# A change to a kernel

A Trainium2 kernel in raw Bass. Each change is traced through the code before it is run; then its result is given, and at the end why.

## The inputs

From the reference program:

~~~python
kernel_name = 'mk_conv_attn_hybrid_d2_conv_nhwc256_r4_432037'
~~~

The reference program's inputs, by name, type and shape:

~~~text
x: float32 [4, 16, 16, 64]
L0_conv_offset_w: float32 [3, 3, 64, 27]
L0_conv_offset_b: float32 [1, 1, 1, 27]
L0_conv_dcn_weight: float32 [64, 64, 3, 3]
L1_attn_w_qkv: float32 [768, 64]
L1_attn_w_out: float32 [64, 256]
L1_attn_b_out: float32 [64]
L1_attn_w1: float32 [256, 64]
L1_attn_wv: float32 [256, 64]
L1_attn_w2: float32 [64, 256]
L1_attn_ln1_g: float32 [64]
L1_attn_ln1_b: float32 [64]
L1_attn_ln2_g: float32 [64]
L1_attn_ln2_b: float32 [64]
L1_ffn_U_i: float32 [64, 64]
L1_ffn_V_i: float32 [64, 64]
L1_ffn_b_i: float32 [64]
L1_ffn_U_f: float32 [64, 64]
L1_ffn_V_f: float32 [64, 64]
L1_ffn_b_f: float32 [64]
L1_ffn_U_c: float32 [64, 64]
L1_ffn_V_c: float32 [64, 64]
L1_ffn_b_c: float32 [64]
L1_ffn_U_o: float32 [64, 64]
L1_ffn_V_o: float32 [64, 64]
L1_ffn_b_o: float32 [64]
~~~

## The kernel

This version passes the check below. Parts that the changes do not touch are left out, as marked.

~~~python
from contextlib import ExitStack
import numpy as np
import concourse.bass as bass
from concourse import mybir
F32 = mybir.dt.float32
BF16 = mybir.dt.bfloat16
ALU = mybir.AluOpType
ACT = mybir.ActivationFunctionType
AX = mybir.AxisListType
P = 128
B, SIDE, C = 4, 16, 64
N = SIDE * SIDE
TAPS = 9
OFFS = 3 * TAPS
OFFS2 = 2 * OFFS
ZC = TAPS * C // 2
HALVES = N // P
NHEADS, HD = 8, 32
HG = NHEADS * HD // P
HPG = NHEADS // HG
DFF = 256
FT = DFF // P
TT = 32
NT = N // TT
STEPS = TT
HC = C // 2
RING = 2 * STEPS
HATS_AT = 3
BATCH = 3
TOKENS_AT = (4, 7, 10)
CHANNELS_AT = (5, 8, 11)
KEYS_AT = (4, 7, 10)
VALUES_AT = (6, 9)
SLOTS = 2 * BATCH
TURNS = 3
UNIT_RING = 4
FIRST = -9
EXP_SHIFT = 20.0
HEADS = (11, 19)
FIRST_TILE_FROM = 18
PROJECT = 18
SUMMED = 21
WIDEN = 20
GELU = 20
PROJECTED = 19
GATED = 22
PRODUCT = 23
NARROW = 24
NARROWED = 26
STATS = (21, 26, 28)
AGGR = (22, 26, 29)
CENTRED = (24, 27)
SCALED = (25, 28, 30)
CELL_INPUT = 30
CELL_READY = 31
LEAD = 32
OUT_LAG = 2
GN_EPS = LN_EPS = 1e-5
COLS_LOAD = 4608
COLS_GROUPS = 4096
NS_STEP = 780
NS_FILL = 54
MOST = 3 * 512
COLS_EARLY = 512
NS_SCORES, NS_TURN, NS_WEIGH, NS_QUERIES = 570, 300, 320, 580
NS_PROJECT, NS_WIDEN, NS_NARROW, NS_INPUT, NS_PRELOAD, NS_STATES = 430, 545, 420, 140, 600, 210
K_ID, K_PAIR = 0, P
K_BASE = K_PAIR + P
K_GRID = K_BASE + HALVES * TAPS * 2
K_MASK = K_GRID + SIDE
K_END = K_MASK
CW_OW, CW_OB = 0, TAPS * OFFS2
CW_END = CW_OB + 1
AW_QKV, AW_OUT, AW_W1, AW_WV = 0, 768, 768 + HG * C, 768 + HG * C + DFF
AW_W2 = AW_WV + DFF
AW_BO = AW_W2 + FT * C
AW_END = AW_BO + 1
LW_V, LW_U, LW_END = 0, 3 * C, 6 * C
VEC_BO, VEC_G1, VEC_B1, VEC_G2, VEC_B2 = range(5)
def hybrid_kernel(nc, x_fm2, x_fm, conv_w, dcn_w, attn_w, lstm_w, vecs, consts, out):
    ctx = ExitStack()
    with ctx:
        def sb(name, shape, dt=F32):
            return ctx.enter_context(nc.sbuf_tensor(name, shape, dt))
        def bank(name):
            return ctx.enter_context(nc.psum_tensor(name, [P, 512], F32))
        def sem(name):
            return ctx.enter_context(nc.semaphore(name))
        X2 = sb("X2", [P, 2, N])
        X = sb("X", [C, B, N])
        CW = sb("CW", [P, CW_END])
        DW = sb("DW", [P, 2, TAPS * C])
        AW = sb("AW", [P, AW_END])
        LW = sb("LW", [C + 1, LW_END])
        VEC = sb("VEC", [P, 5, C])
        K = sb("K", [P, K_END])
# ... lines 97 to 100 left out
        OW = CW[:, CW_OW:CW_OB].rearrange("p (t o) -> p t o", t=TAPS)
        OB = CW[0:OFFS2, CW_OB:CW_OB + 1]
# ... lines 103 to 108 left out
        XN = sb("XN", [P, 2, SIDE + 2, SIDE + 2])
        XC = sb("XC", [P, 2, N])
        OM = sb("OM", [OFFS2, 2, N])
        POS = sb("POS", [P, 2, B, TAPS, HALVES])
        MK = sb("MK", [P, B, TAPS, HALVES])
        HAT = sb("HAT", [P, 2, B, TAPS, HALVES, SIDE])
        A = sb("A", [P, SLOTS, HALVES, N])
        AT = sb("AT", [P, SLOTS, 2, HALVES, P])
        Z = sb("Z", [P, 2, B, TAPS, C])
        T0F = sb("T0F", [C, B, N])
        T0 = sb("T0", [P, NT, C])
        st0 = sb("st0", [P, B, HALVES, 6])
        mv0 = sb("mv0", [P, B, HALVES, 2])
        rs0 = sb("rs0", [P, B, HALVES])
        T0T = sb("T0T", [P, B, HALVES, C])
        YT = sb("YT", [P, B, HALVES, 2, C])
        Y = sb("Y", [P, NT, C])
        YB = sb("YB", [P, NT, C])
        TB = sb("TB", [P, NT, C])
        YF = sb("YF", [P, B, N])
        KF = sb("KF", [P, HG, B, N])
        V = sb("V", [P, B, HALVES, NHEADS * HD])
        QS = sb("QS", [P, HG, B, TT])
        nmax = sb("nmax", [P, UNIT_RING])
        rinv = sb("rinv", [P, UNIT_RING])
        E = sb("E", [P, UNIT_RING, N])
        ET = sb("ET", [P, 2, HALVES, P])
        O = sb("O", [P, HG, TT, B])
        AY = sb("AY", [P, P])
        R1 = sb("R1", [P, C])
        R2 = sb("R2", [P, C])
        X1 = sb("X1", [P, C])
        GE = sb("GE", [P, FT, P])
        FF = sb("FF", [P, FT, P])
        st = sb("st", [P, 3, 6])
        mv = sb("mv", [P, 3, 2])
        rs = sb("rs", [P, 3, 1])
        half_neg = sb("half_neg", [P, NT])
        T1 = sb("T1", [P, NT, C])
        LN3 = sb("LN3", [P, C])
        XT = sb("XT", [C + 1, NT, TT, B])
        VW = sb("VW", [P, 3, C])
        UW = sb("UW", [C + 1, 3, C])
        H = sb("H", [P, RING, B])
        SU = sb("SU", [C, B, 3])
        TO = sb("TO", [C, B])
        OUT = sb("OUT", [P, 2, C])
        FB = sb("FB", [P, 512], BF16)
# ... lines 157 to 160 left out
        b_cv = banks[4:6]
        b_x, b_y, b_k = banks[3], banks[6], banks[7]
        b_c0, b_c1, b_cs, b_s0, b_s1, b_et, b_pv, b_t = banks
        b_cell = [b_c0, b_c1]
        b_s = [b_s0, b_s1]
        b_s_first = [b_s1, b_c1, b_et]
        b_et_first, b_pv_first, b_pv_last = b_cs, b_c0, b_et
        CS = b_cs[C:P, 0:3 * B].rearrange("p (b q) -> p b q", q=3)
        TC = b_cs[C:P, 3 * B:4 * B]
        GT = b_cs[0:C, 0:3 * B].rearrange("p (b q) -> p b q", q=3)
        ld_x, ld_x1, ld_cw, ld_dw, ld_aw, ld_lw, ld_k, ld_v, zeroed, fb_zero, cs_zero = (sem(n) for n in (
            "ld_x", "ld_x1", "ld_cw", "ld_dw", "ld_aw", "ld_lw", "ld_k", "ld_v", "zeroed", "fb_zero", "cs_zero"))
        v_link = sem("v_link")
        p_link = sem("p_link")
        gn_sent, gn_avg, gn_var, gn_rs, xn_done, xc_done = (sem(n) for n in (
            "gn_sent", "gn_avg", "gn_var", "gn_rs", "xn_done", "xc_done"))
        om_mm, om_low, om_sb, omt_done, mask_act, dist, hat_abs, hat_act = (sem(n) for n in (
            "om_mm", "om_low", "om_sb", "omt_done", "mask_act", "dist", "hat_abs", "hat_act"))
        z_mm, z_sb, a_done, at_mm, at_sb, cv_mm, t0f_done = (sem(n) for n in (
            "z_mm", "z_sb", "a_done", "at_mm", "at_sb", "cv_mm", "t0f_done"))
        t0_mm, t0_sb, ln0_st, ln0_mv, ln0_rs, y_done, yt_mm, yf_done = (sem(n) for n in (
            "t0_mm", "t0_sb", "ln0_st", "ln0_mv", "ln0_rs", "y_done", "yt_mm", "yf_done"))
        t0_moved, y_moved, e_first = sem("t0_moved"), sem("y_moved"), sem("e_first")
        k_mm, k_sb, v_mm, v_sb, yb_done = (sem(n) for n in ("k_mm", "k_sb", "v_mm", "v_sb", "yb_done"))
        q_mm, q_done, s_mm, s_max, e_done, e_inv, e_norm, et_mm, et_sb, pv_mm, o_done = (sem(n) for n in (
            "q_mm", "q_done", "s_mm", "s_max", "e_done", "e_inv", "e_norm", "et_mm", "et_sb", "pv_mm", "o_done"))
        yf_mm, o_early = sem("yf_mm"), sem("o_early")
        y_mm, r_done, ay_done, h_mm, ge_done, ff_done, ff_mm, t_mv, t_rs, t1_done, ln3_done, xt_mm, xt_done = (
            sem(n) for n in ("y_mm", "r_done", "ay_done", "h_mm", "ge_done", "ff_done", "ff_mm", "t_mv",
                             "t_rs", "t1_done", "ln3_done", "xt_mm", "xt_done"))
        centred, x1_done = sem("centred"), sem("x1_done")
        s_neg, gated = sem("s_neg"), sem("gated")
        st_done = sem("st_done")
        tp_link = sem("tp_link")
        lw_done, ig_mm, o_mm, gates, o_gate, u_done, cell, tanh_c, h_done = (sem(n) for n in (
            "lw_done", "ig_mm", "o_mm", "gates", "o_gate", "u_done", "cell", "tanh_c", "h_done"))
        out_mm, out_add, stored = (sem(n) for n in ("out_mm", "out_add", "stored"))
        block = ctx.enter_context(nc.Block())
        GROUPS = [(b, k) for b in range(B) for k in range(TAPS)]
        UNITS = [(hg, b) for hg in range(HG) for b in range(B)]
        NU = len(UNITS)
        LAST = NT * STEPS
        def start(m):
            return m * STEPS - LEAD
        def at(g):
            return [(m, g - start(m)) for m in range(NT) if (FIRST if m else FIRST_TILE_FROM) <= g - start(m) < LEAD]
        def leaving(g):
            m, o = divmod(g - OUT_LAG, STEPS)
            return m - 1 if o == 0 and 1 <= m <= NT else None
        SCORES_AT = [-3] + [2 * u - 1 for u in range(1, NU)]
        EXP_AT = [2 * u for u in range(NU)]
        SUM_AT = [2 * u + 1 for u in range(NU)]
        TURN_AT = [2 * u + 2 for u in range(NU)]
        TURNED_AT = [2 * u + 3 for u in range(NU)]
        WEIGH_AT = [2 * u + 4 for u in range(NU)]
        def queries_at(m):
            return -6 if m == 1 else -9
        EVERY = range(start(0) + FIRST_TILE_FROM, LAST + OUT_LAG + 2)
        def unit(m, u):
            return UNITS[u] if m else (u % HG, u // HG)
        def score_bank(m, u):
            return b_s[u % 2] if m else b_s_first[u % 3]
        def sum_of(m, u):
            return score_bank(m, u)[:, N:N + 1]
        def normalised_on_pool(n):
            return n if n <= NU - 2 else max(NU, n) - 2
        def queries_ready(m):
            return B + m
        def gate_out(m, gate, rows, cols):
            half, place = ((0, 0), (0, P), (C, 0))[gate]
            return b_cell[m % 2][half + rows.start:half + rows.stop, place + cols.start:place + cols.stop]
        @block.sync
        def _(sp):
# ... lines 234 to 238 left out
            for b in range(B):
                sp.wait_ge(t0_sb, b + 1)
                for q in range(P // TT):
                    sp.dma_start(T0[b:P:B, q::P // TT, :], T0T[TT * q:TT * (q + 1), b, :, :]).then_inc(t0_moved, 16)
                sp.wait_ge(y_done, b + 1)
                for q in range(P // TT):
                    sp.dma_start(Y[b:P:B, q::P // TT, :], YT[TT * q:TT * (q + 1), b, :, 0, :]).then_inc(y_moved, 16)
            for m in range(NT):
                sp.wait_ge(out_add, m + 1)
# ... lines 248 to 252 left out
        def _(pool):
            def link(ins, n=[0]):
                n[0] += 1
                ins.then_inc(p_link, 1)
                pool.wait_ge(p_link, n[0])
            nc.gpsimd.memset(XN[:], 0.0).then_inc(zeroed, 1)
# ... lines 259 to 264 left out
            pool.wait_ge(gn_var, 1)
            link(nc.gpsimd.tensor_scalar(gvar[:], gvar[:], GN_EPS, None, ALU.add))
            nc.gpsimd.tensor_tensor(grs[:, :, 0], gvar[:, :, 0], half_neg[:, 0:2], ALU.pow).then_inc(gn_rs, 1)
            pool.wait_ge(ld_lw, 16)
            for g, s in ((0, 0.5), (1, 1.0), (2, 0.5)):
                nc.gpsimd.tensor_scalar(VW[0:C, g, :], LW[0:C, LW_V + C * g:LW_V + C * (g + 1)], 0.5 * s, None,
                                        ALU.mult).then_inc(lw_done, 1)
                nc.gpsimd.tensor_scalar(UW[:, g, :], LW[:, LW_U + C * g:LW_U + C * (g + 1)], s, None,
                                        ALU.mult).then_inc(lw_done, 1)
            def first_root(b):
                pool.wait_ge(ln0_mv, b + 1)
                link(nc.gpsimd.tensor_scalar(rs0[:, b, :], mv0[:, b, :, 1], LN_EPS, None, ALU.add))
                nc.gpsimd.tensor_tensor(rs0[:, b, :], rs0[:, b, :], half_neg[:, 0:HALVES], ALU.pow).then_inc(ln0_rs, 1)
            def residuals():
                pool.wait_ge(ld_v, 16)
                pool.wait_ge(y_moved, 16 * B * P // TT)
                nc.gpsimd.tensor_tensor(YB[:], Y[:], VEC[:, VEC_BO:VEC_BO + 1, :].to_broadcast([P, NT, C]),
                                        ALU.add).then_inc(yb_done, 1)
                pool.wait_ge(t0_moved, 16 * B * P // TT)
                nc.gpsimd.tensor_tensor(TB[:], T0[:], VEC[:, VEC_B2:VEC_B2 + 1, :].to_broadcast([P, NT, C]),
                                        ALU.add).then_inc(yb_done, 1)
            def inverse_root(m, j):
                i = 3 * m + j + 1
                pool.wait_ge(t_mv, i)
                nc.gpsimd.tensor_scalar(rs[:, j, :], mv[:, j, 1:2], LN_EPS, None, ALU.add).then_inc(tp_link, 1)
                pool.wait_ge(tp_link, i)
                nc.gpsimd.tensor_tensor(rs[:, j, :], rs[:, j, :], half_neg[:, 0:1], ALU.pow).then_inc(t_rs, 1)
            def normalised(m, u):
                i = NU * m + u
                pool.wait_ge(e_inv, i + 1)
                r = i % UNIT_RING
                nc.gpsimd.tensor_scalar(E[:, r, :], E[:, r, :], rinv[:, r:r + 1], 1.0, ALU.mult, ALU.mult
                                        ).then_inc(e_norm, 1)
# ... lines 298 to 309 left out
        def _(pe):
            def fill(cols, idle):
                while cols >= 128:
                    n = min(cols, 512)
                    nc.tensor.matmul(idle[:, 0:n], FB[:, 0:P], FB[:, 0:n], start=True, stop=True)
                    cols -= n
# ... lines 316 to 319 left out
            nc.tensor.matmul(b_misc[:, 0:4], pair, gme[:].rearrange("p j s -> p (j s)"),
                             start=True, stop=True).then_inc(gn_avg, 1)
            fill(COLS_GROUPS, banks[7])
            pe.wait_ge(ld_cw, 16)
# ... lines 324 to 330 left out
            def z(i):
                b, pt = divmod(i, 2)
                if i >= 3:
                    pe.wait_ge(z_sb, 2 * (i - 2))
                for m in range(2):
                    nc.tensor.matmul(b_z[2 * (i % 3) + m][:, 0:ZC],
                                     XC[:, b // 2, P * pt:P * (pt + 1)], DW[:, b % 2, ZC * m:ZC * (m + 1)],
                                     start=True, stop=True).then_inc(z_mm, 1)
            pe.wait_ge(ld_dw, 16)
            pe.wait_ge(xc_done, 2)
# ... lines 341 to 364 left out
            def gather(g):
                b, k = GROUPS[g]
                pe.wait_ge(at_sb, g + 1)
                if k == 0 and b >= 2:
                    pe.wait_ge(t0f_done, 2 * (b - 1))
                for pt in range(2):
                    mm = nc.tensor.matmul(b_cv[b % 2][C * pt:C * (pt + 1), 0:N], Z[:, pt, b, k, :],
                                          AT[:, g % SLOTS, pt, :, :], start=(k == 0), stop=(k == TAPS - 1))
                mm.then_inc(cv_mm, 1)
            def tokens(b):
                pe.wait_ge(t0f_done, 2 * (b + 1))
                if b == 0:
                    pe.wait_ge(z_sb, 4 * B)
                else:
                    pe.wait_ge(yf_done, b)
                for h in range(HALVES):
                    mm = nc.tensor.transpose(b_x[:, C * h:C * (h + 1)], T0F[:, b, P * h:P * (h + 1)], ident[0:C, 0:C])
                mm.then_inc(t0_mm, 1)
            def channels(b):
                pe.wait_ge(y_done, b + 1)
                for h in range(HALVES):
                    mm = nc.tensor.transpose(b_x[:, P * h:P * (h + 1)], YT[:, b, h, :, :].rearrange("p d c -> p (d c)"),
                                             ident)
                mm.then_inc(yt_mm, 1)
            def keys_queries(b):
# ... lines 390 to 395 left out
                for hg in range(HG):
                    r = slice(C * hg, C * (hg + 1))
                    nc.tensor.matmul((b_y, b_k)[hg][:, 0:N], AW[r, AW_QKV + 256 + P * hg:AW_QKV + 256 + P * (hg + 1)],
                                     YF[r, b, :], start=True, stop=True).then_inc(k_mm, 1)
                for hg in range(HG):
                    if b == B - 1:
# ... lines 402 to 408 left out
            def values(b):
                pe.wait_ge(k_sb, 2 * (b + 1))
                pe.wait_ge(q_done, b + 1)
                for h in range(HALVES):
                    r = slice(C * h, C * (h + 1))
                    mm = nc.tensor.matmul((b_y, b_k)[h][:, 0:256], YF[r, b, P * h:P * (h + 1)],
                                          AW[r, AW_QKV + 512:AW_QKV + 768], start=True, stop=True)
                mm.then_inc(v_mm, 1)
            def queries(m):
                pe.wait_ge(et_sb, NU * m)
                pe.wait_ge(r_done, 2 * m - 1)
                for hg in range(HG):
                    mm = nc.tensor.matmul(b_et[:, P * hg:P * (hg + 1)], AW[0:C, AW_QKV + P * hg:AW_QKV + P * (hg + 1)],
                                          YF[0:C, :, TT * m:TT * (m + 1)], start=True, stop=True)
                mm.then_inc(q_mm, 1)
            def scores(m, u):
                hg, b = unit(m, u)
                i = NU * m + u
                if m == 0:
                    pe.wait_ge(k_sb, 2 * (b + 1))
                    pe.wait_ge(q_done, b + 1)
                elif u == 0:
                    pe.wait_ge(q_done, queries_ready(m))
                if i == 0:
                    pe.wait_ge(t0f_done, 2 * (B - 1))
# ... lines 434 to 445 left out
            def turn_probs(m, u):
                i = NU * m + u
                if m >= 1 and u == 0:
                    pe.wait_ge(q_done, queries_ready(m))
                elif i >= 1:
                    pe.wait_ge(et_sb, i)
# ... lines 452 to 538 left out
            def project(m, hg):
                pe.wait_ge(o_done, HG * m + hg + 1)
                mm = nc.tensor.matmul(b_et[:, 0:C], O[:, hg, :, :].rearrange("p t b -> p (t b)"),
                                      AW[:, AW_OUT + C * hg:AW_OUT + C * (hg + 1)], start=(hg == 0), stop=(hg == HG - 1),
                                      skip_group_check=True)
                if hg == HG - 1:
                    mm.then_inc(y_mm, 1)
            def widen(m, part):
                dst = (b_t, b_pv)[part]
                pe.wait_ge(ay_done, m + 1)
                for j in range(FT):
                    w = AW_W1 + P * (FT * part + j)
                    mm = nc.tensor.matmul(dst[:, P * j:P * (j + 1)], AW[:, w:w + P], AY[:], start=True, stop=True)
                mm.then_inc(h_mm, 1)
            def narrow(m):
                pe.wait_ge(ff_done, m + 1)
                for j in range(FT):
                    mm = nc.tensor.matmul(b_t[:, 0:C], FF[:, j, :], AW[:, AW_W2 + C * j:AW_W2 + C * (j + 1)],
                                          start=(j == 0), stop=(j == FT - 1))
                mm.then_inc(ff_mm, 1)
            def turn_input(m):
                pe.wait_ge(ln3_done, m + 1)
                nc.tensor.transpose(b_t[0:C, 0:P], LN3[:], ident).then_inc(xt_mm, 1)
            def turn_states(m):
                pe.wait_ge(h_done, STEPS * (m + 1))
                pe.wait_ge(xt_done, min(m + 2, NT))
                r = slice(STEPS * (m % 2), STEPS * (m % 2) + STEPS)
                nc.tensor.transpose(b_t[:, 0:C], H[0:C, r, :].rearrange("p s b -> p (s b)"), ident[0:C, 0:C]
                                    ).then_inc(out_mm, 1)
            def preload(m):
                pe.wait_ge(xt_done, m + 1)
                if m >= 2:
                    pe.wait_ge(gates, STEPS * (m - 1))
                    pe.wait_ge(o_gate, STEPS * (m - 1))
                else:
                    pe.wait_ge(lw_done, 6)
                    pe.wait_ge(zeroed, 7)
                for gate in range(3):
                    nc.tensor.matmul(gate_out(m, gate, slice(0, C), slice(0, P)), UW[:, gate, :],
                                     XT[:, m, :, :].rearrange("p s b -> p (s b)"), start=(gate != 1), stop=True,
                                     skip_group_check=True)
            def planned(g):
                ns = 0
                for m, o in at(g):
                    ns += NS_QUERIES * (o == queries_at(m)) + NS_SCORES * (o in SCORES_AT) + NS_WEIGH * (o in WEIGH_AT)
                    ns += NS_TURN * (o in TURN_AT) + NS_PROJECT * (o in (PROJECT, PROJECT + 1)) + NS_PROJECT // 2 * (o == PROJECT + 2)
                    ns += NS_WIDEN * (o in (WIDEN, WIDEN + 1)) + NS_NARROW * (o == NARROW)
                    ns += NS_INPUT * (o == CELL_INPUT) + NS_PRELOAD * (o == CELL_READY)
                return ns + NS_STATES * (leaving(g) is not None)
# ... lines 588 to 616 left out
            def gate_sums(m, s, gate):
                for r in (slice(0, HC), slice(HC, C)):
                    mm = nc.tensor.matmul(gate_out(m, gate, r, slice(B * s, B * (s + 1))), VW[0:C, gate, r],
                                          H[0:C, (STEPS * m + s - 1) % RING, :], start=False, stop=True,
                                          skip_group_check=True)
                return mm
            for g in EVERY:
                if 0 <= g < LAST:
# ... lines 625 to 629 left out
                    idle = b_cell[(m + 1) % 2]
                    cols = min(P * ((NS_STEP - planned(g)) // NS_FILL), MOST)
                    if g == LAST - 1:
                        cols = 0
# ... lines 634 to 639 left out
        def _(act):
            act.dma_start(K[:], consts).then_inc(ld_k, 16)
            act.dma_start(X[:], x_fm).then_inc(ld_x1, 16)
            act.dma_start(LW[:], lstm_w).then_inc(ld_lw, 16)
            nc.scalar.preload_act_table(ACT.Sigmoid)
            act.wait_ge(gn_rs, 1)
            act.wait_ge(xn_done, 2)
# ... lines 647 to 649 left out
            def z_out(i):
                b, pt = divmod(i, 2)
                for m in range(2):
                    act.wait_ge(z_mm, 2 * i + m + 1)
                    nc.scalar.copy(Z[:, pt, b, :, :].rearrange("p k f -> p (k f)")[:, ZC * m:ZC * (m + 1)],
                                   b_z[2 * (i % 3) + m][:, 0:ZC]).then_inc(z_sb, 1)
            act.wait_ge(om_mm, 1)
            for j in range(2):
                nc.scalar.activation(OM[:, j, :], b_om[0:OFFS2, N * j:N * (j + 1)], ACT.Identity, bias=OB
                                     ).then_inc(om_low, 1)
            z_out(0)
            act.wait_ge(omt_done, 1)
            for i in range(4):
                j, h = divmod(i, 2)
                src = b_omt[:, OFFS2 * i:OFFS2 * (i + 1)].rearrange("p (b o) -> p b o", b=2)[:, :, 18:27]
                nc.scalar.activation(MK[:, 2 * j:2 * j + 2, :, h], src, ACT.Tanh, scale=0.5).then_inc(mask_act, 1)
            def hats_abs(b):
                v = HAT[:, :, b, :, :, :].rearrange("p d k h v -> p d (k h v)")
                act.wait_ge(dist, b + 1)
                nc.scalar.activation(v, v, ACT.Abs).then_inc(hat_abs, 1)
            def hats_relu(b):
                v = HAT[:, :, b, :, :, :].rearrange("p d k h v -> p d (k h v)")
                act.wait_ge(hat_abs, b + 1)
                nc.scalar.activation(v, v, ACT.Relu, bias=1.0, scale=-1.0).then_inc(hat_act, 1)
            z_out(1)
            z_out(2)
# ... lines 676 to 679 left out
            def tokens_out(b):
                act.wait_ge(t0_mm, b + 1)
                act.wait_ge(ln0_st, b + 1)
                nc.scalar.copy(T0T[:, b, :, :].rearrange("p h c -> p (h c)"), b_x[:, 0:P]).then_inc(t0_sb, 1)
            def channels_out(b):
                act.wait_ge(yt_mm, b + 1)
                nc.scalar.copy(YF[:, b, :], b_x[:, 0:N]).then_inc(yf_done, 1)
            def keys_out(b):
                for hg in range(HG if b < B - 1 else 1):
                    act.wait_ge(k_mm, 2 * b + hg + 1)
                    if hg == 0 and b < B - 1:
                        act.wait_ge(q_done, b + 1)
                    nc.scalar.copy(KF[:, hg, b, :], (b_y, b_k)[hg][:, 0:N]).then_inc(k_sb, 1)
            def values_out(b):
                act.wait_ge(v_mm, b + 1)
                for h in range(HALVES if b < B - 2 else 1):
                    nc.scalar.copy(V[:, b, h, :], (b_y, b_k)[h][:, 0:256]).then_inc(v_sb, 1)
            def exponents(m, u):
                i = NU * m + u
                act.wait_ge(s_max, i + 1)
                if i >= UNIT_RING:
                    act.wait_ge(et_mm, i - UNIT_RING + 1)
                r = i % UNIT_RING
                nc.scalar.activation(E[:, r, :], score_bank(m, u)[:, 0:N], ACT.Sigmoid, bias=nmax[:, r:r + 1],
                                     accum_out=sum_of(m, u)).then_inc(e_done, 1)
            def turned(m, u):
                i = NU * m + u
                act.wait_ge(et_mm, i + 1)
                if i >= 2:
                    act.wait_ge(pv_mm, i - 1)
                nc.scalar.copy(ET[:, i % 2, :, :].rearrange("p h q -> p (h q)"), (b_et if m else b_et_first)[:, 0:N]
                               ).then_inc(et_sb, 1)
            for g, (b, k) in enumerate(GROUPS):
                if k == HATS_AT and b + 1 < B:
                    hats_abs(b + 1)
                if k == HATS_AT + 2 and b + 1 < B:
                    hats_relu(b + 1)
                act.wait_ge(at_mm, g + 1)
                if g >= SLOTS:
                    act.wait_ge(cv_mm, g - SLOTS + 1)
                nc.scalar.copy(AT[:, g % SLOTS, :, :, :].rearrange("p a h q -> p (a h q)"), b_at[g % TURNS][:]
                               ).then_inc(at_sb, 1)
                j = g // BATCH
                if g % BATCH == BATCH - 1:
                    if j in TOKENS_AT:
                        tokens_out(TOKENS_AT.index(j))
                    if j in CHANNELS_AT:
                        channels_out(CHANNELS_AT.index(j))
                    if j in VALUES_AT:
                        values_out(VALUES_AT.index(j))
                    if j - 1 in KEYS_AT[:-1]:
                        keys_out(KEYS_AT.index(j - 1))
            keys_out(2)
            tokens_out(3)
            exponents(0, 0)
            exponents(0, 1)
            values_out(2)
            channels_out(3)
            keys_out(3)
            exponents(0, 2)
            turned(0, 0)
            turned(0, 1)
            exponents(0, 3)
            values_out(3)
            turned(0, 2)
            for u in range(4, NU):
                exponents(0, u)
                turned(0, u - 1)
            turned(0, NU - 1)
            def queries_out(m):
                act.wait_ge(q_mm, B + m)
                act.wait_ge(s_mm, NU * m)
                nc.scalar.mul(QS[:].rearrange("p g b t -> p (g b t)"), b_et[:, 0:2 * P], HD ** -0.5).then_inc(q_done, 1)
            def gelu(m):
                act.wait_ge(h_mm, 2 * m + 1)
                ge = GE[:].rearrange("p j q -> p (j q)")
                nc.scalar.activation(ge, b_t[:, 0:FT * P], ACT.Erf, scale=2 ** -0.5).then_inc(ge_done, 1)
            act.wait_ge(zeroed, 7)
            for g in EVERY:
                if 0 <= g < LAST:
                    m, s = divmod(g, STEPS)
                    act.wait_ge(ig_mm, g + 1)
                    nc.scalar.activation(GT[:, :, 1:3].rearrange("p b g -> p g b"),
                                         b_cell[m % 2][0:C, 0:2 * P].rearrange("p (g s b) -> p g s b", g=2, b=B)[:, :, s, :],
                                         ACT.Tanh).then_inc(gates, 1)
                    act.wait_ge(o_mm, g + 1)
                    nc.scalar.activation(TO[:], gate_out(m, 2, slice(0, C), slice(B * s, B * (s + 1))), ACT.Tanh
                                         ).then_inc(o_gate, 1)
                    act.wait_ge(cell, g + 1)
                    nc.scalar.activation(TC, CS[:, :, 2], ACT.Tanh, scale=0.5).then_inc(tanh_c, 1)
                for m, o in at(g):
                    if m > 0 and o == queries_at(m) + 1:
                        queries_out(m)
                    if m > 0 and o in EXP_AT:
                        exponents(m, EXP_AT.index(o))
                    if m > 0 and o in TURNED_AT:
                        turned(m, TURNED_AT.index(o))
                    if o == PROJECTED:
                        act.wait_ge(yf_mm, m + 1)
                        nc.scalar.activation(AY[0:C, :], b_t[0:C, 0:P], ACT.Identity, bias=AW[0:C, AW_BO:AW_BO + 1]
                                             ).then_inc(ay_done, 1)
                    if o == GELU:
                        gelu(m)
        @block.vector
        def _(dve):
            def link(ins, n=[0]):
                n[0] += 1
                ins.then_inc(v_link, 1)
                dve.wait_ge(v_link, n[0])
            nc.vector.memset(FB[:], 0.0).then_inc(fb_zero, 1)
            dve.wait_ge(ld_x, 16)
            for j in range(2):
                ins = nc.vector.bn_stats(gstat[:, j, :], X2[:, j, :])
            link(ins)
            for j in range(2):
                ins = nc.vector.bn_aggr(gmv[:, j, :], gstat[:, j, :])
            link(ins)
            nc.vector.tensor_copy(gme[:, :, 0:1], gmv[:, :, 0:1]).then_inc(gn_sent, 1)
            link(nc.vector.tensor_tensor(gsq[:], gmv[:, :, 0:1], gmv[:, :, 0:1], ALU.mult))
            nc.vector.tensor_tensor(gme[:, :, 1:2], gsq[:], gmv[:, :, 1:2], ALU.add).then_inc(gn_sent, 1)
            dve.wait_ge(gn_avg, 1)
            link(nc.vector.tensor_copy(gmv[:].rearrange("p j s -> p (j s)"), b_misc[:, 0:4]))
            link(nc.vector.tensor_tensor(gsq[:], gmv[:, :, 0:1], gmv[:, :, 0:1], ALU.mult))
            nc.vector.tensor_tensor(gvar[:], gmv[:, :, 1:2], gsq[:], ALU.subtract).then_inc(gn_var, 1)
            dve.wait_ge(zeroed, 7)
            dve.wait_ge(gn_rs, 1)
            for j in range(2):
                nc.vector.tensor_scalar(XN[:, j, 1:SIDE + 1, 1:SIDE + 1],
                                        X2[:, j, :].rearrange("p (y x) -> p y x", y=SIDE),
                                        gmv[:, j, 0:1], grs[:, j, :], ALU.subtract, ALU.mult).then_inc(xn_done, 1)
            for j in range(2):
                dve.wait_ge(om_low, j + 1)
# ... lines 812 to 816 left out
            for i in range(4):
# ... lines 818 to 820 left out
                for bb in range(2):
                    ins = nc.vector.tensor_tensor(POS[:, :, 2 * j + bb, :, h].rearrange("p d k -> p k d"),
                                                  src[:, bb], base[:, h], ALU.add)
            link(ins)
            pos = POS[:].rearrange("p d b k h -> p (d b k h)")
            nc.vector.tensor_scalar(MK[:], MK[:], 0.5, 0.5, ALU.mult, ALU.add)
            link(nc.vector.tensor_scalar(pos, pos, 0.0, float(SIDE + 1), ALU.max, ALU.min))
            def distances(b):
                kh = TAPS * HALVES
                p_b = POS[:, :, b, :, :].rearrange("p d k h -> p d (k h)")
                nc.vector.tensor_tensor(HAT[:, :, b, :, :, :].rearrange("p d k h v -> p d (k h) v"),
                                        p_b[:, :, :, None].to_broadcast([P, 2, kh, SIDE]),
                                        grid[:, None, None, :].to_broadcast([P, 2, kh, SIDE]),
                                        ALU.subtract).then_inc(dist, 1)
            def masked(b):
                dve.wait_ge(hat_act, b + 1)
                v = HAT[:, 0, b, :, :, :].rearrange("p k h v -> p (k h) v")
                m = MK[:, b, :, :].rearrange("p k h -> p (k h)")
                link(nc.vector.tensor_tensor(v, v, m[:, :, None].to_broadcast([P, TAPS * HALVES, SIDE]), ALU.mult))
            def sampled(b):
                dve.wait_ge(cv_mm, TAPS * (b + 1))
                if b == 0:
                    dve.wait_ge(ld_x1, 16)
                low, high = (b_cv[b % 2][C * i:C * (i + 1), 0:N] for i in range(2))
                nc.vector.tensor_tensor(T0F[:, b, :], low, X[:, b, :], ALU.add).then_inc(t0f_done, 1)
                dve.wait_ge(t0f_done, 2 * b + 1)
                nc.vector.tensor_tensor(T0F[:, b, :], high, T0F[:, b, :], ALU.add).then_inc(t0f_done, 1)
            def token_stats(b):
                dve.wait_ge(t0_mm, b + 1)
                for h in range(HALVES):
                    ins = nc.vector.bn_stats(st0[:, b, h, :], b_x[:, C * h:C * (h + 1)])
                ins.then_inc(ln0_st, 1)
                dve.wait_ge(ln0_st, b + 1)
                for h in range(HALVES):
                    ins = nc.vector.bn_aggr(mv0[:, b, h, :], st0[:, b, h, :])
                ins.then_inc(ln0_mv, 1)
            def token_norm(b):
                dve.wait_ge(ln0_rs, b + 1)
                dve.wait_ge(t0_sb, b + 1)
                for h in range(HALVES):
                    ins = nc.vector.tensor_scalar(YT[:, b, h, :, :], T0T[:, b, h, None, :].to_broadcast([P, 2, C]),
                                                  mv0[:, b, h, 0:1], rs0[:, b, h:h + 1], ALU.subtract, ALU.mult)
                ins.then_inc(y_done, 1)
            def first_queries(b):
                dve.wait_ge(q_mm, b + 1)
                if b == B - 1:
                    ins = nc.vector.tensor_scalar(QS[:, :, b, :], b_x[:, 0:HG * TT].rearrange("p (g t) -> p g t", g=HG),
                                                  HD ** -0.5, None, ALU.mult)
                else:
                    for hg in range(HG):
                        ins = nc.vector.tensor_scalar(QS[:, hg, b, :], (b_y, b_k)[hg][:, N:N + TT], HD ** -0.5, None,
                                                      ALU.mult)
                ins.then_inc(q_done, 1)
            def last_keys():
                dve.wait_ge(k_mm, 2 * B)
                nc.vector.tensor_copy(KF[:, 1, B - 1, :], b_k[:, 0:N]).then_inc(k_sb, 1)
            def second_values(b):
                dve.wait_ge(v_mm, b + 1)
                nc.vector.tensor_copy(V[:, b, 1, :], b_k[:, 0:256]).then_inc(v_sb, 1)
            def largest(m, u):
                i = NU * m + u
                dve.wait_ge(s_mm, i + 1)
                r = i % UNIT_RING
                nc.vector.tensor_reduce(nmax[:, r:r + 1], score_bank(m, u)[:, 0:N], AX.X, ALU.max, negate=True
                                        ).then_inc(s_neg, 1)
            def shifted(m, u):
                i = NU * m + u
                dve.wait_ge(s_neg, i + 1)
                r = i % UNIT_RING
                nc.vector.tensor_scalar(nmax[:, r:r + 1], nmax[:, r:r + 1], EXP_SHIFT, None, ALU.subtract
                                        ).then_inc(s_max, 1)
            def inverse_sum(m, u):
                i = NU * m + u
                dve.wait_ge(e_done, i + 1)
                if i >= UNIT_RING:
                    dve.wait_ge(e_norm, normalised_on_pool(i - UNIT_RING + 1))
                r = i % UNIT_RING
                nc.vector.reciprocal(rinv[:, r:r + 1], sum_of(m, u)).then_inc(e_inv, 1)
            def normalised(u):
                dve.wait_ge(e_inv, u + 1)
                r = u % UNIT_RING
                nc.vector.tensor_scalar(E[:, r, :], E[:, r, :], rinv[:, r:r + 1], None, ALU.mult).then_inc(e_first, 1)
            distances(0)
            distances(1)
            for g, (b, k) in enumerate(GROUPS):
                if k == 0:
                    masked(b)
                if k == 3 and b + 2 < B:
                    distances(b + 2)
# ... lines 910 to 912 left out
                nc.vector.tensor_tensor(A[:, g % SLOTS, :, :].rearrange("p h (y x) -> p h y x", y=SIDE),
                                        HAT[:, 0, b, k, :, :, None].to_broadcast(sh),
                                        HAT[:, 1, b, k, :, None, :].to_broadcast(sh), ALU.mult).then_inc(a_done, 1)
                j, last = divmod(g, BATCH)
                if last == BATCH - 1 and j in TOKENS_AT:
                    sampled(TOKENS_AT.index(j))
                if last == 1 and j in CHANNELS_AT:
                    token_stats(CHANNELS_AT.index(j))
                if last == 0 and j - 2 in TOKENS_AT:
                    token_norm(TOKENS_AT.index(j - 2))
                if last == 0 and j - 3 in TOKENS_AT:
                    first_queries(TOKENS_AT.index(j - 3))
            def heads_early(hg):
                dve.wait_ge(pv_mm, NU - HG)
                nc.vector.tensor_copy(O[:, hg, :, 0:B - 1].rearrange("p t b -> p b t"),
                                      b_pv_first[:, P * hg:P * hg + TT * (B - 1)].rearrange("p (b t) -> p b t", b=B - 1)
                                      ).then_inc(o_early, 1)
            def heads_last(hg):
                dve.wait_ge(pv_mm, NU)
                nc.vector.tensor_copy(O[:, hg, :, B - 1], b_pv_last[:, P * hg + TT * (B - 1):P * (hg + 1)]).then_inc(o_done, 1)
            token_norm(2)
            sampled(3)
            first_queries(2)
            token_stats(3)
            largest(0, 0)
            shifted(0, 0)
            largest(0, 1)
            shifted(0, 1)
            token_norm(3)
            second_values(2)
            inverse_sum(0, 0)
            inverse_sum(0, 1)
            largest(0, 2)
            shifted(0, 2)
            last_keys()
            first_queries(3)
            inverse_sum(0, 2)
            largest(0, 3)
            shifted(0, 3)
            second_values(3)
            inverse_sum(0, 3)
            for u in range(4, NU):
                largest(0, u)
                shifted(0, u)
                if u >= 5:
                    inverse_sum(0, u - 1)
            normalised(6)
            inverse_sum(0, 7)
            normalised(7)
            for hg in range(HG):
                heads_early(hg)
            for hg in range(HG):
                heads_last(hg)
            def heads_out(m, hg):
                dve.wait_ge(pv_mm, NU * m + B * (hg + 1))
                dve.wait_ge(y_mm, m)
                nc.vector.tensor_copy(O[:, hg, :, :].rearrange("p t b -> p b t"),
                                      b_pv[:, P * hg:P * (hg + 1)].rearrange("p (b t) -> p b t", b=B)).then_inc(o_done, 1)
            def norm_stats(m, j, src):
                nc.vector.bn_stats(st[:, j, :], src).then_inc(st_done, 1)
            def norm_aggr(m, j):
                dve.wait_ge(st_done, 3 * m + j + 1)
                nc.vector.bn_aggr(mv[:, j, :], st[:, j, :]).then_inc(t_mv, 1)
            def norm_apply(m, j, dst, src):
                dve.wait_ge(t_rs, 3 * m + j + 1)
                return nc.vector.tensor_scalar(dst, src, mv[:, j, 0:1], rs[:, j, :], ALU.subtract, ALU.mult)
            def centre(m, j, r, gain):
                dve.wait_ge(t_mv, 3 * m + j + 1)
                nc.vector.scalar_tensor_tensor(out=r, in0=r, scalar=mv[:, j, 0:1], in1=VEC[:, gain, :],
                                               op0=ALU.subtract, op1=ALU.mult).then_inc(centred, 1)
            def scale(m, j, dst, r, bias):
                dve.wait_ge(centred, 2 * m + j + 1)
                dve.wait_ge(t_rs, 3 * m + j + 1)
                return nc.vector.scalar_tensor_tensor(out=dst, in0=r, scalar=rs[:, j, :], in1=bias,
                                                      op0=ALU.mult, op1=ALU.add)
            def beside_gates(g):
                for m, o in at(g):
                    if m == 0 and o == FIRST_TILE_FROM:
                        dve.wait_ge(et_sb, NU)
                        nc.vector.memset(CS, 0.0).then_inc(cs_zero, 1)
                        nc.vector.memset(GT[:, :, 0], 0.0).then_inc(cs_zero, 1)
                    if m > 0 and o in EXP_AT:
                        largest(m, EXP_AT.index(o))
                    if m > 0 and o in HEADS:
                        heads_out(m, HEADS.index(o))
                    if o == SUMMED:
                        dve.wait_ge(y_mm, m + 1)
                        if m == 0:
                            dve.wait_ge(yb_done, 1)
                        nc.vector.tensor_tensor(R1[:], b_et[:, 0:C], YB[:, m, :], ALU.add).then_inc(r_done, 1)
                    if m == 0 and o == AGGR[0]:
                        norm_aggr(m, 0)
                    if o == GATED:
                        ge = GE[:].rearrange("p j q -> p (j q)")
                        dve.wait_ge(ge_done, m + 1)
                        nc.vector.scalar_tensor_tensor(out=ge, in0=ge, scalar=1.0, in1=b_t[:, 0:FT * P],
                                                       op0=ALU.add, op1=ALU.mult).then_inc(gated, 1)
                    if o == CENTRED[0]:
                        centre(m, 0, R1[:], VEC_G1)
                    if o == SCALED[0]:
                        scale(m, 0, X1[:], R1[:], VEC[:, VEC_B1, :]).then_inc(x1_done, 1)
                    if o == PRODUCT:
                        dve.wait_ge(gated, m + 1)
                        dve.wait_ge(h_mm, 2 * m + 2)
                        nc.vector.tensor_tensor(FF[:].rearrange("p j q -> p (j q)"), b_pv[:, 0:FT * P],
                                                GE[:].rearrange("p j q -> p (j q)"), ALU.mult).then_inc(ff_done, 1)
                    if o == NARROWED:
                        dve.wait_ge(ff_mm, m + 1)
                        dve.wait_ge(x1_done, m + 1)
                        nc.vector.scalar_tensor_tensor(out=R2[:], in0=b_t[:, 0:C], scalar=0.5, in1=X1[:],
                                                       op0=ALU.mult, op1=ALU.add).then_inc(r_done, 1)
                    if o == STATS[1]:
                        dve.wait_ge(r_done, 2 * m + 2)
# ... lines 1026 to 1028 left out
                    if o == SCALED[1]:
                        if m == 0:
                            dve.wait_ge(yb_done, 2)
                        scale(m, 1, T1[:, m, :], R2[:], TB[:, m, :]).then_inc(t1_done, 1)
                    if o == AGGR[2]:
                        norm_aggr(m, 2)
                    if o == SCALED[2]:
                        norm_apply(m, 2, LN3[:], T1[:, m, :]).then_inc(ln3_done, 1)
                    if o == CELL_READY:
                        dve.wait_ge(xt_mm, m + 1)
                        nc.vector.tensor_copy(XT[0:C, m, :, :].rearrange("p t b -> p (t b)"), b_t[0:C, 0:P]
                                              ).then_inc(xt_done, 1)
                if leaving(g - 1) is not None:
                    m = leaving(g - 1)
                    dve.wait_ge(out_mm, m + 1)
                    if m >= 2:
                        dve.wait_ge(stored, 16 * (m - 1))
                    nc.vector.scalar_tensor_tensor(out=OUT[:, m % 2, :], in0=b_t[:, 0:C], scalar=0.5, in1=T1[:, m, :],
                                                   op0=ALU.mult, op1=ALU.add).then_inc(out_add, 1)
            def beside_tanh(g):
                for m, o in at(g):
                    if m > 0 and o in SUM_AT:
                        inverse_sum(m, SUM_AT.index(o))
                    if m > 0 and o in EXP_AT:
                        shifted(m, EXP_AT.index(o))
                    if o == STATS[0]:
                        dve.wait_ge(r_done, 2 * m + 1)
                        norm_stats(m, 0, R1[:])
                    if m > 0 and o == AGGR[0]:
                        norm_aggr(m, 0)
                    if o == STATS[2]:
                        dve.wait_ge(t1_done, m + 1)
                        norm_stats(m, 2, T1[:, m, :])
                    if o == AGGR[1]:
                        norm_aggr(m, 1)
            for g in EVERY:
                cell_step = 0 <= g < LAST
                if cell_step:
                    if g >= 1:
                        dve.wait_ge(h_done, g)
                    else:
                        dve.wait_ge(cs_zero, 2)
                    nc.vector.scalar_tensor_tensor(out=SU[:, :, 2], in0=H[0:C, (g - 1) % RING, :], scalar=0.5,
                                                   in1=CS[:, :, 2], op0=ALU.mult, op1=ALU.mult).then_inc(u_done, 1)
                beside_gates(g)
                if cell_step:
                    dve.wait_ge(gates, g + 1)
                    dve.wait_ge(u_done, g + 1)
                    nc.vector.tensor_tensor_scan(CS.rearrange("p b q -> p (b q)"),
                                                 GT.rearrange("p b q -> p (b q)"),
                                                 SU[:].rearrange("p b q -> p (b q)"), 0.0,
                                                 op0=ALU.mult, op1=ALU.add).then_inc(cell, 1)
                beside_tanh(g)
                if cell_step:
# ... lines 1083 to 1086 left out
                    nc.vector.scalar_tensor_tensor(out=H[0:C, g % RING, :], in0=TO[:], scalar=1.0, in1=TC,
                                                   op0=ALU.add, op1=ALU.mult).then_inc(h_done, 1)
def shape_constants():
    k = np.zeros((P, K_END), np.float32)
    p = np.arange(P)
    k[p, K_ID + p] = 1.0
    k[:, K_PAIR:K_PAIR + P] = np.where(p[:, None] // 2 == p[None, :] // 2, 0.5, 0.0)
    base = np.zeros((P, HALVES, TAPS, 2), np.float32)
    for h in range(HALVES):
# ... lines 1096 to 1136 left out
def kernel(**inputs):
    import concourse.bacc as _bacc
    from concourse.bass_utils import run_bass_kernel_spmd as _run
    nc = _bacc.Bacc("TRN2", target_bir_lowering=False, num_devices=1)
    arrays = packed(inputs)
    args = [nc.dram_tensor(f"in_{n}", a.shape, F32, kind="ExternalInput").ap() for n, a in arrays.items()]
    out = nc.dram_tensor("out_0_dram", (NT, P, C), F32, kind="ExternalOutput").ap()
    hybrid_kernel(nc, *args, out)
    r = _run(nc, [{f"in_{n}": a for n, a in arrays.items()}], core_ids=[0])
    tiles = r.results[0]["out_0_dram"].reshape(NT, TT, B, C)
    return tiles.transpose(2, 0, 1, 3).reshape(B, SIDE, SIDE, C)
~~~

## The check

Each version is built for the chip and then run in the instruction-level simulator with its race detector on. The run must end, and the outputs must be finite and agree with the reference within bounds. A version can fail by a data race, a semaphore race, a deadlock, NaN or inf, wrong values, a read of memory that it has not written, or a refusal by the build. The simulator fills memory that was never written with NaN and refuses most reads of bytes that still belong to an earlier tile.

## Change 1, to the kernel above

~~~diff
--- before.py
+++ after.py
@@ -36,6 +36,7 @@
 UNIT_RING = 4
 FIRST = -9
 EXP_SHIFT = 20.0
+FLT_MAX = 3.0e38
 HEADS = (11, 19)
 FIRST_TILE_FROM = 18
 PROJECT = 18
@@ -133,6 +134,7 @@
         rinv = sb("rinv", [P, UNIT_RING])
         E = sb("E", [P, UNIT_RING, N])
         ET = sb("ET", [P, 2, HALVES, P])
+        JUNK = sb("JUNK", [P, UNIT_RING, N])
         O = sb("O", [P, HG, TT, B])
         AY = sb("AY", [P, P])
         R1 = sb("R1", [P, C])
@@ -189,7 +191,7 @@
             sem(n) for n in ("y_mm", "r_done", "ay_done", "h_mm", "ge_done", "ff_done", "ff_mm", "t_mv",
                              "t_rs", "t1_done", "ln3_done", "xt_mm", "xt_done"))
         centred, x1_done = sem("centred"), sem("x1_done")
-        s_neg, gated = sem("s_neg"), sem("gated")
+        gated = sem("gated")
         st_done = sem("st_done")
         tp_link = sem("tp_link")
         lw_done, ig_mm, o_mm, gates, o_gate, u_done, cell, tanh_c, h_done = (sem(n) for n in (
@@ -700,7 +702,7 @@
                 if i >= UNIT_RING:
                     act.wait_ge(et_mm, i - UNIT_RING + 1)
                 r = i % UNIT_RING
-                nc.scalar.activation(E[:, r, :], score_bank(m, u)[:, 0:N], ACT.Sigmoid, bias=nmax[:, r:r + 1],
+                nc.scalar.activation(E[:, r, :], score_bank(m, u)[:, 0:N], ACT.Sigmoid, bias=nmax[:, r:r + 1], scale=-1.0,
                                      accum_out=sum_of(m, u)).then_inc(e_done, 1)
             def turned(m, u):
                 i = NU * m + u
@@ -749,7 +751,7 @@
             def queries_out(m):
                 act.wait_ge(q_mm, B + m)
                 act.wait_ge(s_mm, NU * m)
-                nc.scalar.mul(QS[:].rearrange("p g b t -> p (g b t)"), b_et[:, 0:2 * P], HD ** -0.5).then_inc(q_done, 1)
+                nc.scalar.mul(QS[:].rearrange("p g b t -> p (g b t)"), b_et[:, 0:2 * P], -(HD ** -0.5)).then_inc(q_done, 1)
             def gelu(m):
                 act.wait_ge(h_mm, 2 * m + 1)
                 ge = GE[:].rearrange("p j q -> p (j q)")
@@ -865,10 +867,10 @@
                 dve.wait_ge(q_mm, b + 1)
                 if b == B - 1:
                     ins = nc.vector.tensor_scalar(QS[:, :, b, :], b_x[:, 0:HG * TT].rearrange("p (g t) -> p g t", g=HG),
-                                                  HD ** -0.5, None, ALU.mult)
+                                                  -(HD ** -0.5), None, ALU.mult)
                 else:
                     for hg in range(HG):
-                        ins = nc.vector.tensor_scalar(QS[:, hg, b, :], (b_y, b_k)[hg][:, N:N + TT], HD ** -0.5, None,
+                        ins = nc.vector.tensor_scalar(QS[:, hg, b, :], (b_y, b_k)[hg][:, N:N + TT], -(HD ** -0.5), None,
                                                       ALU.mult)
                 ins.then_inc(q_done, 1)
             def last_keys():
@@ -881,14 +883,10 @@
                 i = NU * m + u
                 dve.wait_ge(s_mm, i + 1)
                 r = i % UNIT_RING
-                nc.vector.tensor_reduce(nmax[:, r:r + 1], score_bank(m, u)[:, 0:N], AX.X, ALU.max, negate=True
-                                        ).then_inc(s_neg, 1)
-            def shifted(m, u):
-                i = NU * m + u
-                dve.wait_ge(s_neg, i + 1)
-                r = i % UNIT_RING
-                nc.vector.tensor_scalar(nmax[:, r:r + 1], nmax[:, r:r + 1], EXP_SHIFT, None, ALU.subtract
-                                        ).then_inc(s_max, 1)
+                if i >= UNIT_RING:
+                    dve.wait_ge(s_max, i - UNIT_RING + 1)
+                nc.vector.tensor_scalar(JUNK[:, r, :], score_bank(m, u)[:, 0:N], EXP_SHIFT, FLT_MAX, ALU.subtract, ALU.min,
+                                        accum_out=nmax[:, r:r + 1]).then_inc(s_max, 1)
             def inverse_sum(m, u):
                 i = NU * m + u
                 dve.wait_ge(e_done, i + 1)
@@ -935,25 +933,20 @@
             first_queries(2)
             token_stats(3)
             largest(0, 0)
-            shifted(0, 0)
             largest(0, 1)
-            shifted(0, 1)
             token_norm(3)
             second_values(2)
             inverse_sum(0, 0)
             inverse_sum(0, 1)
             largest(0, 2)
-            shifted(0, 2)
             last_keys()
             first_queries(3)
             inverse_sum(0, 2)
             largest(0, 3)
-            shifted(0, 3)
             second_values(3)
             inverse_sum(0, 3)
             for u in range(4, NU):
                 largest(0, u)
-                shifted(0, u)
                 if u >= 5:
                     inverse_sum(0, u - 1)
             normalised(6)
@@ -1049,8 +1042,6 @@
                 for m, o in at(g):
                     if m > 0 and o in SUM_AT:
                         inverse_sum(m, SUM_AT.index(o))
-                    if m > 0 and o in EXP_AT:
-                        shifted(m, EXP_AT.index(o))
                     if o == STATS[0]:
                         dve.wait_ge(r_done, 2 * m + 1)
                         norm_stats(m, 0, R1[:])
~~~

### Trace

1. The hunks, in order.
- `FLT_MAX = 3.0e38`: new constant.
- `JUNK = sb("JUNK", [P, UNIT_RING, N])`: new SBUF tensor, fp32.
- Semaphore `s_neg` is removed.
- `exponents`: `scale=-1.0` is added to the Sigmoid; touches `E`, the score bank, `nmax`, `sum_of`.
- `queries_out` and both arms of `first_queries`: the factor becomes `-(HD ** -0.5)`; touches `QS`.
- `largest`: `tensor_reduce` is replaced by one `tensor_scalar` with `accum_out=nmax[:, r:r + 1]` and output `JUNK[:, r, :]`; it increments `s_max` and gains a wait on `s_max`. `shifted` is deleted.
- The calls of `shifted` go from the tile 0 sequence and from `beside_tanh`.

2. Space. `JUNK` takes 4 × 256 × 4 = 4096 bytes per partition. Could that overflow SBUF? The large printed tensors in bytes: `Z` 18432, `HAT` 9216, `A` 12288, `AT` 12288, `KF` 8192, `V` 8192, `DW` 4608, `AW` about 8200, `E` 4096, and `X`, `T0F`, `YF`, `YT`, `XT` 4096 each. With the smaller ones the sum is near 150 KiB, far below the limit. Lines 97 to 100, 103 to 108 and 157 to 160 are left out.

3. Sign of the scores. Are all writers of `QS` negated? The printed writers are `first_queries` with `b < 3` (two `tensor_scalar` from `b_y`, `b_k`), `first_queries(3)` (from `b_x`), and `queries_out(m)` for m = 1 to 7. All three carry the minus. The matmul of `scores` is left out. With `QS` entering it linearly, the bank now holds t = −s where it held s. The printed readers of `score_bank(m, u)[:, 0:N]` are `largest` and `exponents`, and both are changed. Column N, `sum_of`, holds a sum of positive values and keeps its sign.

4. The intended arithmetic. Before: `nmax` = −max(s) − 20 and E = Sigmoid(s − max(s) − 20). The Trainium skill, page "ScalarE: Activation LUTs", gives an activation as func(scale · in + bias). After: the argument is −t + `nmax` = s + `nmax`. The old value returns if `nmax` = min(t − 20) = −max(s) − 20. So the change needs the accumulator output to be the minimum along the free dimension of (t − 20).

5. What does `accum_out` of this `tensor_scalar` hold? The operands are scalar1 = 20, op0 = subtract, scalar2 = 3.0e38, op1 = min. Read as an elementwise clamp, min(x, 3e38) is x, so the constant has a use only as the neutral start of a min reduction, or as a harmless second operation. If op1 is the reducing operation, the result is min(t − 20) whether 3e38 is the seed or is applied per element or after the reduction: step 4 is met. If the accumulator added instead, `nmax` would be about −20 × 256 = −5120 plus the row sum, Sigmoid would give 0, `sum_of` 0 and `reciprocal` inf. The Trainium skill, page "Advanced Engine Details and Errata", states that the vector engine has a per-partition accumulator for a fused tensor-scalar and reduce; which operation reduces, the Trainium skill does not say. The printed lines are consistent with op1. This stays an open risk, not a shown fault.

6. Legality. The instruction has one tensor input, in PSUM, two immediates, an fp32 SBUF output [128, 256] and an fp32 SBUF accumulator [128, 1]. The PSUM page limits a vector instruction to one PSUM tensor input; one is used. 3.0e38 is below the fp32 maximum of about 3.4e38, so the immediate is finite. All operands start at partition 0.

7. `s_max` counts. NU = 8, NT = 8, i runs 0 to 63. One increment per unit came from `shifted`; one per unit now comes from `largest`. Tile 0 calls `largest(0, 0)` to `(0, 7)` in order; `beside_gates` calls `largest(m, u)` at o = 0, 2, …, 14 for m = 1 to 7, and windows of successive tiles at these offsets lie 32 steps apart, so i ascends. One engine increments, so `act.wait_ge(s_max, i + 1)` is met only by unit i. The new wait: i = 0 to 3 none; i = 4 waits for 1; i = 8 for 5; i = 63 for 60. Each value is given by an earlier vector instruction, so it cannot block for ever.

8. `JUNK`. Who reads it? Nobody. Slot r = i % 4 is written at i and i + 4, on the same engine. `dve.wait_ge(s_max, i - UNIT_RING + 1)` orders that write after write: i = 4 rewrites slot 0 after `s_max` ≥ 1, the completion of i = 0.

9. `nmax`, write after read. `largest(i)` writes slot r, which `exponents(i − 4)` read as bias. The old first write had only `s_mm` ≥ i + 1, so is the read ordered? Vector waits on `e_done` come earlier in its stream. For i = 4, `inverse_sum(0, 3)` has waited `e_done` ≥ 4, covering unit 0. For i = 7, `inverse_sum(0, 5)` has waited for 6, covering unit 3. For i = 8, `inverse_sum(0, 7)` has waited for 8, covering unit 4. For m ≥ 1, `inverse_sum(m, u − 1)` at o = 2u − 1 precedes `largest(m, u)` at o = 2u; i = 63 follows `e_done` ≥ 63. For u = 0 and m ≥ 2, `inverse_sum(m − 1, 7)` at o = 15 precedes it. `dve.wait_ge(e_done, i + 1)` closes every case.

10. `nmax`, read after write. `exponents` waits `s_max` ≥ i + 1, attached by `.then_inc` to the instruction that carries `accum_out`. The Trainium skill, page "VectorE: DVE Perf Modes", notes that such an operation is two instructions, the main one and an accumulator read. Where the builder places the increment is not printed. The printed `exponents` has the same shape, `accum_out` with `e_done`, which is an indication and not a proof.

11. The score bank. Vector reads columns 0 to 255 and the scalar engine then reads them and writes column 256. Could both touch the bank together? `s_max` now comes from the PSUM reader itself, so `exponents(i)` starts after that read completes. The vector read follows the matmul through `s_mm` ≥ i + 1. The refill of the bank is guarded in the left-out part of `scores`.

12. Waits removed with `shifted`: only `dve.wait_ge(s_neg, i + 1)`. It ordered vector after its own reduce. Did a later vector instruction lean on it? Of the reduce's own accesses, it covered `nmax` and the score bank read. The next vector access of that bank is `inverse_sum(i)`, behind `e_done` ≥ i + 1, which follows `s_max` ≥ i + 1. `s_max` used to imply completion of vector work up to `shifted(i)`; it now fires earlier. Between them in the stream lay the scan, and for m ≥ 1 nothing else at even o ≤ 14 apart from `leaving` work on `b_t` and `OUT`. These touch `b_cs`, `b_t`, `SU`, not `E`, `nmax` or `b_s`, which are all that `exponents` touches. In tile 0 the two were adjacent. No printed use of `s_neg` remains; the left-out parts are not guessed at.

13. Deadlock. The scalar engine in step g waits for `cell` ≥ g + 1, then `s_max`. `largest` is issued before the scan of step g, so `s_max` is available earlier than before and no new cycle forms.

14. Weighing. No fault follows from the printed lines. The riskiest new access is the accumulator write to `nmax[:, r:r + 1]`: its read is closed by `act.wait_ge(s_max, i + 1)` and its overwrite by `dve.wait_ge(e_done, i + 1)`. The remaining risk is the meaning of the accumulator in step 5, which would show as inf or wrong values, then a build refusal of this form. The forecast is a pass.

Verdict before the run: it passes the check (chance of passing: 77 in 100).

### Result

The version passed the check. It also gave the right result on a Trainium2 chip.

## Why change 1 passed

A near version failed with a data race:

~~~text
RaceCondition: Single-core race (core 0)
WRITE(JUNK) without proper synchronization with prior op WRITE(JUNK) which is DVE instruction #106, but this WRITE is only synchronized with DVE instructions through #103.
Prior Instruction I-6947 : DVE TensorScalarPtr wait:S[s_mm]>=1 out=[dt.float32@JUNK_set:[[256, 128], [1, 256]], dt.float32@nmax_set:[[4, 128], [1, 1]]] in=[dt.float32@bank4_set:[[512, 128], [1, 256]], 20, 300000000000000000000000000000000000000] op0=AluOpType.subtract reverse0=False op1=AluOpType.min reverse1=False apply_transpose=False is_tensor_scalar_addr=False is_scalar_tensor_tensor=False is_tensor_tensor_scan=False negate_second_output=False  update:S[s_max]++1
[cut]
~~~

From that version to this one:

~~~diff
--- before.py
+++ after.py
@@ -135,5 +135,5 @@
         E = sb("E", [P, UNIT_RING, N])
         ET = sb("ET", [P, 2, HALVES, P])
-        JUNK = sb("JUNK", [P, N])
+        JUNK = sb("JUNK", [P, UNIT_RING, N])
         O = sb("O", [P, HG, TT, B])
         AY = sb("AY", [P, P])
@@ -884,5 +884,7 @@
                 dve.wait_ge(s_mm, i + 1)
                 r = i % UNIT_RING
-                nc.vector.tensor_scalar(JUNK[:], score_bank(m, u)[:, 0:N], EXP_SHIFT, FLT_MAX, ALU.subtract, ALU.min,
+                if i >= UNIT_RING:
+                    dve.wait_ge(s_max, i - UNIT_RING + 1)
+                nc.vector.tensor_scalar(JUNK[:, r, :], score_bank(m, u)[:, 0:N], EXP_SHIFT, FLT_MAX, ALU.subtract, ALU.min,
                                         accum_out=nmax[:, r:r + 1]).then_inc(s_max, 1)
             def inverse_sum(m, u):
~~~

The fused `tensor_scalar` writes a full tile that nobody reads, and `JUNK` is where the change could most easily have broken. In the near version every `largest` wrote the same `JUNK[:]`, with only `dve.wait_ge(s_mm, i + 1)`, a wait on the tensor engine. The message names the prior write, I-6947: `wait:S[s_mm]>=1` makes it `largest(0, 0)`, DVE instruction #106. The later write is cut; it is likely `largest(0, 1)`, next in the stream, synchronized only through #103.

The deciding rule comes from the message: two writes of the same bytes on the vector engine need between them a wait that covers the first or an explicit drain, even when the data is dead. The Trainium skill, page "VectorE: DVE Perf Modes", reports stale data for a same-engine read after write, not for this case; harm on a chip from that race is not run.

Here `JUNK[:, r, :]` gives units 0 to 3 separate slots, so neighbours share no bytes. The rewrite of slot r at i ≥ 4 follows `dve.wait_ge(s_max, i - UNIT_RING + 1)`. The earlier `dve.wait_ge(e_done, i + 1)` of `inverse_sum` likely implies that order too, since `exponents` waits on `s_max`; the ring without the new wait is not run. The right result on the chip rules out the sum of step 5 and is consistent with `nmax` holding min(t − 20).

The trace in hindsight. The forecast was right. Step 8 decided it, closing the `JUNK` rewrite that broke the near version, although step 14 ranked `nmax` as riskiest. Step 12 is false in "nothing else at even o ≤ 14 apart from `leaving` work": `leaving(g - 1)` needs o = 3, an odd offset, so that work never lay between `largest` and `shifted`; the conclusion stands. The result settles step 5 against the sum, step 10 (`s_max` covers the accumulator output; the message shows both outputs on one instruction) and the build doubt. Steps 3 and 11 rested on the left-out part of `scores`; step 2 on a partial sum. Step 2 is false in "`AW` about 8200": `AW_END` is 1537, so `AW` takes 6148 bytes per partition; the conclusion stands.

To carry over. When a reduction is fused into a `tensor_scalar` with `accum_out`, treat the unused main output as a real write: check that each reuse of its bytes follows a wait that covers the previous writer, or an explicit drain; separate slots for successive instructions keep such waits away from neighbours.
